# A change to a kernel

A Trainium2 kernel in Tile for eight cores. Each change is traced through the code before it is run; then its result is given, and at the end why.

## The inputs

From the reference program:

~~~python
kernel_name = 'mk_sandwich_d1_jaxref_r4_856e08'
~~~

The reference program's inputs, by name, type and shape, before any split over the cores:

~~~text
L0_attn_hidden_states: bfloat16 [4, 1024, 512]
L0_attn_W_in: bfloat16 [512, 2048]
L0_attn_b_in: bfloat16 [2048]
L0_attn_conv_w: bfloat16 [4, 1024]
L0_attn_conv_b: bfloat16 [1024]
L0_attn_W_x: bfloat16 [1024, 160]
L0_attn_W_dt: bfloat16 [128, 1024]
L0_attn_b_dt: bfloat16 [1024]
L0_attn_W_out: bfloat16 [1024, 512]
L0_attn_b_out: bfloat16 [512]
L0_attn_a_log: bfloat16 [1024, 16]
L0_attn_d_param: bfloat16 [1024]
L0_ffn_SU_ug: bfloat16 [512]
L0_ffn_SU_dp: bfloat16 [2048]
L0_ffn_Wscale_ug: bfloat16 [4096]
L0_ffn_Wscale_dp: bfloat16 [512]
L0_ffn_W_up: bfloat16 [2048, 512]
L0_ffn_W_gate: bfloat16 [2048, 512]
L0_ffn_W_down: bfloat16 [512, 2048]
~~~

## The kernel

This version passes the check below.

~~~python
import numpy as np
import ml_dtypes
from concourse import mybir
import concourse.bass as bass
AF = mybir.ActivationFunctionType
ALU = mybir.AluOpType
BF = mybir.dt.bfloat16
F32 = mybir.dt.float32
G = [list(range(8))]
W8 = ("core_a", "core_b", "hbm")
EPS = 1e-5
def input_shard_spec():
    return {
        "L0_attn_conv_w": (None, W8),
        "L0_attn_conv_b": (W8,),
        "L0_attn_W_x": (W8, None),
        "L0_attn_W_dt": (None, W8),
        "L0_attn_b_dt": (W8,),
        "L0_attn_a_log": (W8, None),
        "L0_attn_d_param": (W8,),
        "L0_ffn_W_up": (W8, None),
        "L0_ffn_W_gate": (W8, None),
        "L0_ffn_W_down": (W8, None),
        "L0_ffn_Wscale_dp": (W8,),
    }
def _had(n):
    h = np.array([[1.0]], dtype=np.float32)
    while h.shape[0] < n:
        h = np.block([[h, h], [h, -h]])
    return h
def kernel(tc, ins, outs):
    nc = tc.nc
    out = outs[0]
    I = {k.split("_", 2)[2]: v for k, v in ins.items()}
    x = I["hidden_states"]
    consts = np.zeros((128, 384), dtype=np.float32)
    consts[:, 0:128] = np.eye(128)
    consts[:, 128:256] = _had(128)
    consts[np.arange(128), 256 + np.arange(128) % 64] = 1.0
    consts[:, 320:384] = -consts[:, 256:320]
    table = nc.inline_tensor(consts.astype(ml_dtypes.bfloat16), name="consts")
    H4 = _had(4)
    H16 = _had(16)
    pid = nc.sync.partition_id()
    from contextlib import ExitStack
    with ExitStack() as es:
        cp = es.enter_context(tc.sbuf_pool(name="cp", bufs=1))
        wp = es.enter_context(tc.sbuf_pool(name="wp", bufs=2))
        psm = es.enter_context(tc.psum_pool(name="psm", bufs=2))
        psd = es.enter_context(tc.psum_pool(name="psd", bufs=2))
        psy = es.enter_context(tc.psum_pool(name="psy", bufs=1))
        dp = es.enter_context(tc.tile_pool(name="dp", bufs=2, space=bass.MemoryType.DRAM))
        def misc(name, dt=F32, n=512):
            return psm.tile([128, n], dt, name=name, tag="misc")
        cst = cp.tile([128, 384], BF, name="cst")
        nc.scalar.dma_start(out=cst[:], in_=table[:])
        ident, had, mask = cst[:, 0:128], cst[:, 128:256], cst[:, 256:320]
        xo = cp.tile([128, 4, 512], BF, name="xo")
        for b0, b1 in ((0, 1), (1, 4)):
            for h in range(2):
                nc.sync.dma_start(
                    out=xo[64 * h:64 * h + 64, b0:b1, :],
                    in_=x[b0:b1, bass.ds(pid * 64 + 512 * h, 64), :].rearrange("b q f -> q b f"),
                )
            if b0 == 0:
                wi = cp.tile([128, 4, 256], BF, name="wi")
                bi = cp.tile([128, 2], BF, name="bi")
                for g in range(2):
                    nc.sync.dma_start(
                        out=wi[:, :, 128 * g:128 * g + 128],
                        in_=I["W_in"][:, bass.ds(pid * 128 + 1024 * g, 128)].rearrange("(c p) d -> p c d", p=128),
                    )
                for g in range(2):
                    nc.sync.dma_start(out=bi[:, g:g + 1], in_=I["b_in"][bass.ds(pid * 128 + 1024 * g, 128)].rearrange("(p o) -> p o", o=1))
        wuwd = wp.tile([128, 4096], BF, name="wuwd", tag="og", bufs=1)
        wu = wuwd[:, 0:2048].rearrange("p (i f) -> p i f", i=4)
        wdn = wuwd[0:64, 2048:4096]
        wsd = cp.tile([64, 1], BF, name="wsd")
        nc.scalar.dma_start(out=wdn, in_=I["W_down"][:, :])
        nc.scalar.dma_start(out=wsd[:], in_=I["Wscale_dp"][:].rearrange("(p o) -> p o", o=1))
        vec = cp.tile([128, 7], BF, name="vec")
        nc.scalar.dma_start(out=vec[:, 0:4], in_=I["conv_w"][:, :].rearrange("k d -> d k"))
        for j, k in enumerate(("conv_b", "b_dt", "d_param")):
            nc.scalar.dma_start(out=vec[:, 4 + j:5 + j], in_=I[k][:].rearrange("(p o) -> p o", o=1))
        wx = cp.tile([128, 160], BF, name="wx")
        nc.scalar.dma_start(out=wx[:], in_=I["W_x"][:, :])
        wdt = cp.tile([128, 128], BF, name="wdt")
        nc.sync.dma_start(out=wdt[:], in_=I["W_dt"][:, :])
        alog = cp.tile([128, 16], BF, name="alog")
        nc.sync.dma_start(out=alog[:], in_=I["a_log"][:, :])
        wo = cp.tile([128, 8, 512], BF, name="wo")
        bo = cp.tile([1, 512], BF, name="bo")
        fv = cp.tile([128, 38], BF, name="fv")
        wug = [cp.tile([128, 8, 2, 256], BF, name=f"wug{c}") for c in range(4)]
        def late_loads_1():
            nc.sync.dma_start(out=fv[:, 36:38], in_=I["Wscale_ug"][bass.ds(pid * 256 + 2048, 256)].rearrange("(c p) -> p c", p=128))
            nc.sync.dma_start(out=fv[:, 0:4], in_=I["SU_ug"][:].rearrange("(c p) -> p c", p=128))
            nc.sync.dma_start(out=bo[:], in_=I["b_out"][:].rearrange("(o f) -> o f", o=1))
            for j in range(4):
                nc.sync.dma_start(out=wo[:, 2 * j:2 * j + 2, :], in_=I["W_out"][256 * j:256 * j + 256, :].rearrange("(c p) f -> p c f", p=128))
        def late_loads_2():
            for g, k in enumerate(("W_up", "W_gate")):
                nc.sync.dma_start(out=wu[:, 2 * g:2 * g + 2, :], in_=I[k][:, :].rearrange("(i p) f -> p i f", p=128))
            nc.sync.dma_start(out=fv[:, 4:20], in_=I["SU_dp"][:].rearrange("(c p) -> p c", p=128))
            nc.sync.dma_start(out=fv[:, 20:36], in_=I["Wscale_ug"][0:2048].rearrange("(c p) -> p c", p=128))
        nhalf = cp.tile([128, 4], F32, name="nhalf")
        nc.vector.memset(nhalf[:], -0.5)
        ones = cp.tile([1, 128], BF, name="ones")
        nc.vector.memset(ones[:], 1.0)
        hid = [cp.tile([128, 1027], BF, name=f"hid{i}") for i in range(2)]
        for hh in hid:
            nc.vector.memset(hh[:, 0:3], 0.0)
        pay = cp.tile([128, 256], BF, name="pay")
        nc.vector.memset(pay[:, 128:256], 0.0)
        vecf = cp.tile([128, 7], F32, name="vecf")
        diag = cp.tile([128, 5, 128], BF, name="diag")
        A = cp.tile([128, 16], F32, name="A")
        mean1 = cp.tile([128, 4], F32, name="mean1")
        nmean1 = cp.tile([128, 4], F32, name="nmean1")
        rstd1 = cp.tile([128, 4], F32, name="rstd1")
        S = {}
        W = {}
        def small(name, n=1):
            return wp.tile([128, n], F32, name=name, tag=name)
        def ln1_stats(b0, b1):
            v1 = small("v1", 4)
            for b in range(b0, b1):
                st = small("st", 6)
                mv = small("mv", 2)
                nc.vector.bn_stats(st[:], xo[:, b, :])
                nc.vector.bn_aggr(mv[:], st[:])
                nc.vector.tensor_copy(mean1[:, b:b + 1], mv[:, 0:1])
                nc.vector.tensor_scalar(v1[:, b:b + 1], mv[:, 1:2], EPS, None, ALU.add)
            nc.gpsimd.tensor_tensor(rstd1[:, b0:b1], v1[:, b0:b1], nhalf[:, b0:b1], ALU.pow)
            nc.vector.tensor_scalar(nmean1[:, b0:b1], mean1[:, b0:b1], -1.0, None, ALU.mult)
        def collective(key, outs_, sems=1):
            c = tc.collective(replica_groups=G, shared_outs=[t if isinstance(t, bass.AP) else t[:] for t in outs_], sems=sems, stream=key)
            S[key] = (c, c.__enter__())
            return S[key][1]
        def close(key):
            S.pop(key)[0].__exit__(None, None, None)
        def warm(k):
            pw = misc("pwarm")
            for _ in range(k):
                nc.tensor.matmul(pw[:, 0:384], ident, cst[:], start=True, stop=True)
        def a_norm(b):
            xn = wp.tile([128, 512], BF, name="xn", tag="xn", bufs=1)
            nc.vector.tensor_scalar(xn[:], xo[:, b, :], mean1[:, b:b + 1], rstd1[:, b:b + 1], ALU.subtract, ALU.mult)
            pt = psm.tile([128, 4, 128], BF, name="pt", tag="misc")
            for c in range(4):
                nc.tensor.transpose(pt[:, c, :], xn[:, 128 * c:128 * c + 128], ident)
            xt = wp.tile([128, 4, 128], BF, name="xt", tag="xt", bufs=1)
            nc.scalar.copy(xt[:], pt[:])
            S["xt", b] = xt
        def c1_ready(b):
            if b == 1:
                xg = wug[3][:].rearrange("p r g i -> p (r g i)").rearrange("p (r c q) -> p r c q", r=8, c=4)
            else:
                xg = wp.tile([128, 8, 4, 128], BF, name="xg", tag="xg", bufs=1)[:]
            S["xg", b] = xg
            collective("c1", [xg])
        def c1_go(b):
            cc, xg = S["c1"][1], S["xg", b]
            inc = cc.remote_dma_broadcast_einops(
                xg.rearrange("p r c q -> p r (c q)"), S.pop(("xt", b))[:].rearrange("p c q -> p (c q)"),
                remote_sem=cc.sems[0], repeat="R p f -> S p R f")
            cc.wait_inc(cc.sems[0], inc, acquire=[xg])
            close("c1")
        def a_hid(b):
            hd, xg = hid[b % 2], S["xg", b]
            for h in range(2):
                if h:
                    yield 1
                ph = misc("ph")
                for c in range(4):
                    nc.tensor.matmul(ph[:].rearrange("p (r q) -> p r q", r=8), wi[:, c, 0:128],
                                     xg[:, :, c, 64 * h:64 * h + 64], start=c == 0, stop=c == 3)
                nc.scalar.activation(hd[:, 3 + 512 * h:515 + 512 * h], ph[:], AF.Identity, bias=bi[:, 0:1])
        def a_conv(b):
            hd = hid[b % 2]
            cv = S["cv", b] = wp.tile([128, 8, 2, 64], BF, name="cv", tag="cv")
            pcs = []
            for h in range(2):
                pc = misc("pc")
                for k in range(4):
                    nc.tensor.matmul(pc[:], diag[:, k, :], hd[:, k + 512 * h:k + 512 * h + 512], start=k == 0, stop=k == 3)
                pcs.append(pc)
            yield 1
            for h, pc in enumerate(pcs):
                nc.scalar.activation(cv[:, :, h, :], pc[:].rearrange("p (s q) -> p s q", s=8), AF.Silu, bias=vec[:, 4:5])
        def a_gate(b):
            xg = S.pop(("xg", b))
            sg = S["sg", b] = wp.tile([128, 1024], BF, name="sg", tag="sg")
            for h in range(2):
                pg = misc("pg")
                for c in range(4):
                    nc.tensor.matmul(pg[:].rearrange("p (r q) -> p r q", r=8), wi[:, c, 128:256],
                                     xg[:, :, c, 64 * h:64 * h + 64], start=c == 0, stop=c == 3)
                nc.scalar.activation(sg[:, 512 * h:512 * h + 512], pg[:], AF.Silu, bias=bi[:, 1:2])
        def a_xp(b):
            xp = S["xp", b] = wp.tile([128, 8, 160], BF, name="xp", tag="xp", bufs=1)
            cvr = S["cv", b][:].rearrange("p s h q -> p s (h q)")
            for s0, s1 in ((0, 3), (3, 6), (6, 8)):
                if s0 == 6:
                    yield 1
                pp = misc("pp")
                for s in range(s0, s1):
                    nc.tensor.matmul(pp[:, 160 * (s - s0):160 * (s - s0) + 160], cvr[:, s, :], wx[:], start=True, stop=True)
                src, dst = pp[:, 0:160 * (s1 - s0)], xp[:, s0:s1, :].rearrange("p s f -> p (s f)")
                if b == 0 and s0 == 3:
                    nc.vector.tensor_copy(dst, src)
                else:
                    nc.scalar.copy(dst, src)
        def c2_ready(b):
            S["xr", b] = wp.tile([128, 8, 160], BF, name="xr", tag="xr", bufs=1)
            collective("c2", [S["xr", b]])
        def c2_go(b):
            cc, xr = S["c2"][1], S["xr", b]
            inc = cc.remote_dma_broadcast_einops(xr[:], S.pop(("xp", b))[:], remote_sem=cc.sems[0], rearrange="R p S f -> S p R f")
            cc.wait_inc(cc.sems[0], inc, acquire=[xr[:]])
            close("c2")
        def a_red(b):
            xr = S.pop(("xr", b))
            pr = misc("pr")
            for r in range(8):
                nc.tensor.matmul(pr[:, 0:128], xr[:, r, 0:128], ident, start=r == 0, stop=r == 7)
            for r in range(8):
                nc.tensor.matmul(pr[0:16, 128:256], xr[:, r, 144:160], ident, start=r == 0, stop=r == 7)
            for r in range(8):
                nc.tensor.matmul(pr[:, 256:272], ident, xr[:, r, 128:144], start=r == 0, stop=r == 7)
            yield 1
            nc.scalar.copy(pay[:, 0:128], pr[:, 0:128])
            nc.scalar.copy(pay[0:16, 128:256], pr[0:16, 128:256])
            bm = wp.tile([128, 16], BF, name="bm", tag="bm", bufs=1)
            nc.scalar.copy(bm[:], pr[:, 256:272])
            yield 1
            bd = S["bd", b] = wp.tile([128, 16, 64], BF, name="bd", tag="xp", bufs=1)
            nc.vector.tensor_tensor(bd[:], bm[:, :, None].to_broadcast([128, 16, 64]),
                                    mask[:, None, :].to_broadcast([128, 16, 64]), ALU.mult)
        def c3a_ready(b):
            S["pyg", b] = wp.tile([128, 8, 256], BF, name="pyg", tag="pyg", bufs=1)
            collective("c3a", [S["pyg", b]])
        def c3a_go(b):
            cc, pyg = S["c3a"][1], S["pyg", b]
            inc = cc.remote_dma_broadcast_einops(pyg[:], pay[:], remote_sem=cc.sems[0], repeat="R p f -> S p R f")
            cc.wait_inc(cc.sems[0], inc, acquire=[pyg[:]])
            close("c3a")
        def c3b_ready(b, j0=0, j1=2):
            S["bdg", b] = S.get(("bdg", b), []) + [wp.tile([128, 8, 8, 64], BF, name="bdg", tag="bdg", bufs=3) for _ in range(j0, j1)]
            collective("c3b", S["bdg", b][j0:j1])
        def c3b_go(b, j0=0, j1=2):
            cc, bdg, bd = S["c3b"][1], S["bdg", b], S["bd", b]
            inc = 0
            for j in range(j0, j1):
                inc += cc.remote_dma_broadcast_einops(
                    bdg[j][:].rearrange("p r n t -> p r (n t)"), bd[:, 8 * j:8 * j + 8, :].rearrange("p n t -> p (n t)"),
                    remote_sem=cc.sems[0], repeat="R p f -> S p R f")
            cc.wait_inc(cc.sems[0], inc, acquire=[t[:] for t in bdg[j0:j1]])
            close("c3b")
        def a_cd(b):
            pyg = S["pyg", b]
            cd = S["cd", b] = dp.tile([16, 1024], BF, name="cd", tag="cd")
            for h in range(2):
                nc.sync.dma_start(
                    out=cd[:, 512 * h:512 * h + 512].rearrange("n (r q) -> n r q", r=8),
                    in_=pyg[0:16, :, 128 + 64 * h:192 + 64 * h])
        def a_cb(b, j):
            t = S["cb", b, j] = wp.tile([128, 2, 1024], BF, name="cb", tag="cb", bufs=4)
            nc.sync.dma_start(
                out=t[:].rearrange("p n t -> p (n t)"),
                in_=S["cd", b][2 * j:2 * j + 2, :].rearrange("n t -> (n t)").rearrange("(o f) -> o f", o=1).to_broadcast([128, 2048]))
        def a_delta(b):
            pyg = S["pyg", b]
            dl = S["dl", b] = wp.tile([128, 1024], F32, name="dl", tag="dl")
            pds = []
            for h in range(2):
                if h and b > 1:
                    yield 1
                pd = misc("pd")
                nc.tensor.matmul(pd[:].rearrange("p (r q) -> p r q", r=8), wdt[:], pyg[:, :, 64 * h:64 * h + 64], start=True, stop=True)
                pds.append(pd)
            for h in range(2):
                nc.scalar.activation(dl[:, 512 * h:512 * h + 512], pds[h][:], AF.Softplus, bias=vec[:, 5:6])
        def a_dx(b):
            dx = S["dx", b] = wp.tile([128, 8, 2, 64], BF, name="dx", tag="yg", bufs=1)
            (nc.vector if b < 2 else nc.gpsimd).tensor_tensor(dx[:].rearrange("p r h q -> p h r q"), S["dl", b][:].rearrange("p (h r q) -> p h r q", h=2, r=8),
                                    S["cv", b][:].rearrange("p r h q -> p h r q"), ALU.mult)
        def a_dxt(b):
            px = psm.tile([128, 8, 128], BF, name="px", tag="misc")
            dxr = S.pop(("dx", b))[:].rearrange("p r h q -> p r (h q)")
            for r in range(8):
                nc.tensor.transpose(px[:, r, :], dxr[:, r, :], ident)
            dxt = S["dxt", b] = wp.tile([128, 8, 128], BF, name="dxt", tag="dxt")
            if b == 0:
                nc.vector.tensor_copy(dxt[:], px[:])
            else:
                nc.scalar.copy(dxt[:], px[:])
        def p_up_scale():
            wsg = cp.tile([128, 2], F32, name="wsg")
            nc.vector.tensor_scalar(wsg[:], fv[:, 36:38], float(512 ** -0.5), None, ALU.mult)
            for i in range(2):
                nc.vector.tensor_scalar(wu[:, 2 + i, :], wu[:, 2 + i, :], wsg[:, i:i + 1], None, ALU.mult)
        def p_up_t():
            wos = S["wos"] = wp.tile([128, 4, 2, 256], BF, name="wos", tag="act", bufs=1)
            for c in range(4):
                pw = psm.tile([128, 4, 128], BF, name="pw", tag="misc")
                for i in range(4):
                    nc.tensor.transpose(pw[:, i, :], wu[:, i, 128 * c:128 * c + 128], ident)
                nc.scalar.copy(wos[:, c].rearrange("p g i -> p (g i)"), pw[:].rearrange("p i f -> p (i f)"))
                if c == 1:
                    yield 1
        def c6_ready(j):
            collective(f"c6{j % 2}", [wug[j]])
        def c6_go(j):
            cc = S[f"c6{j % 2}"][1]
            inc = cc.remote_dma_broadcast_einops(
                wug[j][:].rearrange("p r g i -> p r (g i)"), S["wos"][:, j].rearrange("p g i -> p (g i)"),
                remote_sem=cc.sems[0], repeat="R p f -> S p R f")
            cc.wait_inc(cc.sems[0], inc, acquire=[wug[j][:]])
            close(f"c6{j % 2}")
            if j == 3:
                S.pop("wos")
        def p_dn_scale():
            wsf = cp.tile([64, 1], F32, name="wsf")
            nc.vector.tensor_copy(wsf[:], wsd[:])
            nc.vector.tensor_scalar(wdn, wdn, wsf[:, 0:1], None, ALU.mult)
        def p_dn_had(j):
            if j == 0:
                S["bb"] = wp.tile([128, 4, 4, 64], BF, name="bb", tag="fo", bufs=1)
            pw = psm.tile([128, 2, 4, 64], F32, name="pw2", tag="misc")
            for k1 in range(2):
                for c2 in range(4):
                    for c1 in range(4):
                        nc.tensor.matmul(pw[:, k1, c2, :], wdn[:, 128 * (4 * c1 + c2):128 * (4 * c1 + c2) + 128],
                                         cst[0:64, 256:320] if H4[2 * j + k1, c1] > 0 else cst[0:64, 320:384], start=c1 == 0, stop=c1 == 3)
            nc.scalar.copy(S["bb"][:, 2 * j:2 * j + 2].rearrange("p k c o -> p (k c o)"), pw[:].rearrange("p k c o -> p (k c o)"))
        def p_dn_h():
            rsc = cp.tile([128, 16], F32, name="rsc")
            nc.vector.tensor_tensor(rsc[:], fv[:, 4:20], fv[:, 20:36], ALU.mult)
            nc.vector.tensor_scalar(rsc[:], rsc[:], float(2.0 ** -10), None, ALU.mult)
            nhad = wp.tile([128, 512], BF, name="nhad", tag="jk", bufs=1)[:, 0:128]
            nc.vector.tensor_scalar(nhad, had, -1.0, None, ALU.mult)
            yield 1
            wdo = S["wdo"] = wp.tile([128, 16, 64], BF, name="wdo", tag="x1", bufs=2)
            bb = S.pop("bb")
            for h in range(2):
                ph = psm.tile([128, 2, 4, 64], F32, name="phd", tag="misc")
                for k2 in range(2):
                    for c2 in range(4):
                        nc.tensor.matmul(ph[:, k2], had if H4[2 * h + k2, c2] > 0 else nhad, bb[:, :, c2, :], start=c2 == 0, stop=c2 == 3)
                nc.vector.tensor_tensor(wdo[:].rearrange("p (a b) o -> p b a o", a=4)[:, 2 * h:2 * h + 2], ph[:],
                                        rsc[:].rearrange("p (a b) -> p b a", a=4)[:, 2 * h:2 * h + 2, :, None].to_broadcast([128, 2, 4, 64]), ALU.mult)
        def c7_ready():
            W["wdg"] = cp.tile([128, 8, 16, 64], BF, name="wdg")
            collective("c7", [W["wdg"]])
        def c7_go():
            cc, wdg = S["c7"][1], W["wdg"]
            inc = cc.remote_dma_broadcast_einops(
                wdg[:].rearrange("p r c o -> p r (c o)"), S.pop("wdo")[:].rearrange("p c o -> p (c o)"),
                remote_sem=cc.sems[0], repeat="R p f -> S p R f")
            cc.wait_inc(cc.sems[0], inc, acquire=[wdg[:]])
            close("c7")
        def p_hsu():
            suf = cp.tile([128, 8], F32, name="suf")
            nc.vector.tensor_copy(suf[:, 0:4], fv[:, 0:4])
            nc.vector.tensor_scalar(suf[:, 4:8], fv[:, 0:4], -1.0, None, ALU.mult)
            hsu = W["hsu"] = cp.tile([128, 8, 128], BF, name="hsu")
            for j in range(8):
                nc.vector.tensor_scalar(hsu[:, j, :], had, suf[:, j:j + 1], None, ALU.mult)
        ws = cp.tile([128, 8], F32, name="ws")
        def p_wo_sum():
            for j in range(4):
                nc.vector.tensor_reduce(ws[:, 2 * j:2 * j + 2], wo[:, 2 * j:2 * j + 2, :], mybir.AxisListType.X, ALU.add)
        def p_wo():
            nc.vector.tensor_scalar(ws[:], ws[:], 1.0 / 512, None, ALU.mult)
            bs = cp.tile([1, 1], F32, name="bs")
            nc.vector.tensor_reduce(bs[:], bo[:], mybir.AxisListType.X, ALU.add)
            nc.vector.tensor_scalar(bs[:], bs[:], 1.0 / 512, None, ALU.mult)
            nc.vector.tensor_scalar(bo[:], bo[:], bs[:, 0:1], None, ALU.subtract)
            for r in range(8):
                nc.vector.tensor_scalar(wo[:, r, :], wo[:, r, :], ws[:, r:r + 1], None, ALU.subtract)
                if r % 3 == 2:
                    yield 1
        def rstd_of(ss, tag, lag):
            ve = small(tag + "e")
            rs = small(tag + "r")
            if lag:
                yield 1
            nc.vector.tensor_scalar(ve[:], ss[:], 1.0 / 512, EPS, ALU.mult, ALU.add)
            yield 1
            nc.gpsimd.tensor_tensor(rs[:], ve[:], nhalf[:, 0:1], ALU.pow)
            if lag:
                yield 1
            return rs
        def c4_ready(b):
            S["yr", b] = wp.tile([128, 8, 128], BF, name="yr", tag="yr", bufs=1)
            collective("c4", [S["yr", b]])
        def c4_go(b):
            cc, yr = S["c4"][1], S["yr", b]
            inc = cc.remote_dma_broadcast_einops(yr[:], S.pop(("yg", b))[:], remote_sem=cc.sems[0], rearrange="R p S f -> S p R f")
            cc.wait_inc(cc.sems[0], inc, acquire=[yr[:]])
            close("c4")
        def f_mid(b):
            yr = S.pop(("yr", b))
            po = misc("po")
            nc.tensor.matmul(po[:], ones[:], bo[:], start=True, stop=False)
            for r in range(8):
                nc.tensor.matmul(po[:], yr[:, r, :], wo[:, r, :], start=False, stop=r == 7)
                if r == 3:
                    yield 1
            yield 1
            jk = wp.tile([128, 512], BF, name="jk", tag="jk", bufs=1)
            ss = small("ss2")
            nc.scalar.activation(jk[:], po[:], AF.Square, accum_out=ss[:])
            x1 = S["x1", b] = wp.tile([128, 512], F32, name="x1", tag="x1", bufs=2)
            nc.scalar.copy(x1[:], po[:])
            rs2 = yield from rstd_of(ss, "l2", b < 2)
            nc.vector.scalar_tensor_tensor(x1[:], x1[:], rs2[:, 0:1], xo[:, b, :], ALU.mult, ALU.add)
            yield 1
            jk = wp.tile([128, 512], BF, name="jk", tag="jk", bufs=1)
            ss = small("ss3")
            nc.scalar.activation(jk[:], x1[:], AF.Square, bias=nmean1[:, b:b + 1], accum_out=ss[:])
            rs3 = yield from rstd_of(ss, "l3", b < 2)
            xm = wp.tile([128, 512], BF, name="xm", tag="xn", bufs=1)
            nc.vector.tensor_scalar(xm[:], x1[:], mean1[:, b:b + 1], rs3[:, 0:1], ALU.subtract, ALU.mult)
            yield 1
            pt = psm.tile([128, 4, 128], BF, name="pt2", tag="misc")
            for c in range(4):
                nc.tensor.transpose(pt[:, c, :], xm[:, 128 * c:128 * c + 128], ident)
            xt = wp.tile([128, 4, 128], BF, name="xt2", tag="xt", bufs=1)
            nc.scalar.copy(xt[:], pt[:])
            yield 1
            ph = misc("phx")
            for k in range(4):
                for c in range(4):
                    nc.tensor.matmul(ph[:, 128 * k:128 * k + 128], W["hsu"][:, c + (0 if H4[k, c] > 0 else 4), :],
                                     xt[:, c, :], start=c == 0, stop=c == 3)
            hx = S["hx", b] = wp.tile([128, 4, 128], BF, name="hx", tag="hx", bufs=1)
            nc.scalar.copy(hx[:], ph[:].rearrange("p (k q) -> p k q", k=4))
            S["act", b] = wp.tile([128, 16, 128], BF, name="act", tag="act", bufs=1)
        def proj(b, g, grp, pq=None):
            pq = misc("pq") if pq is None else pq
            for j in range(4):
                ch = 4 * grp + j
                for c in range(4):
                    nc.tensor.matmul(pq[:, 128 * j:128 * j + 128],
                                     wug[c][:, ch // 2, g, 128 * (ch % 2):128 * (ch % 2) + 128],
                                     S["hx", b][:, c, :], start=c == 0, stop=c == 3)
            return pq
        def f_gate(b, grp):
            pq = proj(b, 1, grp)
            sf = S["sf", b, grp] = wp.tile([128, 512], BF, name="sf", tag="sf")[:]
            nc.scalar.activation(sf, pq[:], AF.Silu)
        def f_up(b, grp):
            pq = proj(b, 0, grp)
            yield 1
            nc.vector.tensor_tensor(S["act", b][:, 4 * grp:4 * grp + 4, :].rearrange("p c q -> p (c q)"), pq[:],
                                    S.pop(("sf", b, grp)), ALU.mult)
        def f_down(b):
            act = S.pop(("act", b))
            pf = misc("pf")
            for c in range(16):
                nc.tensor.matmul(pf[:].rearrange("p (r o) -> p r o", r=8), act[:, c, :], W["wdg"][:, :, c, :], start=c == 0, stop=c == 15)
                if c % 4 == 3:
                    yield 1
            fo = wp.tile([128, 512], F32, name="fo", tag="fo", bufs=1)
            src = pf
            if b < 3:
                nc.scalar.copy(fo[:], pf[:])
                src = fo
            yield 1
            st = small("st", 6)
            mv = small("mv", 2)
            nc.vector.bn_stats(st[:], src[:])
            nc.vector.bn_aggr(mv[:], st[:])
            ve = small("l4e")
            rs = small("l4r")
            nc.vector.tensor_scalar(ve[:], mv[:, 1:2], EPS, None, ALU.add)
            yield 1
            nc.gpsimd.tensor_tensor(rs[:], ve[:], nhalf[:, 0:1], ALU.pow)
            nc.vector.tensor_scalar(fo[:], src[:], mv[:, 0:1], rs[:, 0:1], ALU.subtract, ALU.mult)
            ob = S["ob", b] = wp.tile([128, 512], BF, name="ob", tag="ob", bufs=1)
            (nc.vector if b > 1 else nc.gpsimd).tensor_tensor(ob[:], fo[:], S.pop(("x1", b))[:], ALU.add)
        def c5_ready(b):
            S["og", b] = wp.tile([128, 8, 512], BF, name="og", tag="og", bufs=1)
            collective("c5", [S["og", b]])
        def c5_go(b):
            cc, og = S["c5"][1], S["og", b]
            inc = cc.remote_dma_broadcast_einops(og[:], S.pop(("ob", b))[:], remote_sem=cc.sems[0], repeat="R p f -> S p R f")
            cc.wait_inc(cc.sems[0], inc, acquire=[og[:]])
            close("c5")
        def f_store(b):
            og = S.pop(("og", b))
            for h in range(2):
                nc.sync.dma_start(
                    out=out[b, 512 * h:512 * h + 512, :].rearrange("(r q) f -> q r f", r=8),
                    in_=og[64 * h:64 * h + 64, :, :])
        def s_exp(g):
            b, n = divmod(g, 16)
            da = S["da", g] = wp.tile([128, 1024], F32, name="da", tag="da", bufs=4)
            nc.scalar.activation(da[:], S["dl", b][:], AF.Exp, scale=A[:, n:n + 1])
        def s_dbx(g):
            b, n = divmod(g, 16)
            pb = S["pb", g] = psd.tile([128, 1024], F32, name="pb", tag="pb")
            dxt, bdg = S["dxt", b], S["bdg", b]
            for r in range(8):
                for h in range(2):
                    nc.tensor.matmul(pb[:, 512 * h + 64 * r:512 * h + 64 * r + 64],
                                     dxt[64 * h:64 * h + 64, r, :], bdg[n // 8][64 * h:64 * h + 64, r, n % 8, :], start=True, stop=True)
        def s_scan(g):
            hs = S["hs", g] = wp.tile([128, 1024], BF, name="hs", tag="hs", bufs=3)
            nc.vector.tensor_tensor_scan(hs[:], S.pop(("da", g))[:], S.pop(("pb", g))[:], 0.0, ALU.mult, ALU.add)
        def s_hc(g, eng):
            b, n = divmod(g, 16)
            hc = S["hc", g] = wp.tile([128, 1024], BF, name="hc", tag="hc", bufs=3)
            eng.tensor_tensor(hc[:], S.pop(("hs", g))[:], S["cb", b, n // 2][:, n % 2, :], ALU.mult)
        def s_sum(g):
            b, n = divmod(g, 16)
            if n == 0:
                ya = S["ya"] = psy.tile([128, 1024], F32, name="ya", tag="ya")
                for h in range(2):
                    nc.tensor.matmul(ya[:, 512 * h:512 * h + 512].rearrange("p (s q) -> p s q", s=8), diag[:, 4, :],
                                     S["cv", b][:, :, h, :], start=True, stop=False)
            hc = S.pop(("hc", g))
            for h in range(2):
                nc.tensor.matmul(S["ya"][:, 512 * h:512 * h + 512], ident, hc[:, 512 * h:512 * h + 512], start=False, stop=n == 15)
        def s_yg(b):
            yg = S["yg", b] = wp.tile([128, 8, 128], BF, name="yg", tag="yg", bufs=1)
            nc.vector.tensor_tensor(yg[:].rearrange("p s (h q) -> p h s q", h=2),
                                    S.pop("ya")[:].rearrange("p (h s q) -> p h s q", h=2, s=8),
                                    S["sg", b][:].rearrange("p (h s q) -> p h s q", h=2, s=8), ALU.mult)
        ET = mybir.EngineType
        with tc.manual_schedule(engines={ET.PE, ET.Activation, ET.DVE, ET.Pool, ET.SP}):
            late_loads_1()
            ln1_stats(0, 1)
            a_norm(0)
            c1_ready(0)
            nc.scalar.activation(A[:], alog[:], AF.Exp)
            tiny = cp.tile([128, 1], F32, name="tiny")
            nc.scalar.activation(tiny[:], A[:, 0:1], AF.Silu)
            c1_go(0)
            p_dn_scale()
            p_dn_had(0)
            nc.vector.tensor_copy(vecf[:], vec[:])
            for j in range(5):
                nc.vector.tensor_scalar(diag[:, j, :], ident, vecf[:, (0, 1, 2, 3, 6)[j]:(1, 2, 3, 4, 7)[j]], None, ALU.mult)
            nc.vector.tensor_scalar(A[:], A[:], -1.0, None, ALU.mult)
            ln1_stats(1, 4)
            warm(10)
            list(a_hid(0))
            late_loads_2()
            c2_ready(0)
            list(a_conv(0))
            list(a_xp(0))
            c2_go(0)
            a_gate(0)
            p_wo_sum()
            c3a_ready(0)
            red = a_red(0)
            next(red)
            list(red)
            list(p_wo())
            warm(7)
            c3a_go(0)
            c3b_ready(0, 0, 1)
            c3b_go(0, 0, 1)
            a_cd(0)
            list(a_delta(0))
            p_hsu()
            s_exp(0)
            a_dx(0)
            a_dxt(0)
            s_exp(1)
            s_exp(2)
            for j in range(4):
                a_cb(0, j)
            s_dbx(0)
            a_norm(1)
            c1_ready(1)
            c1_go(1)
            c3b_ready(0, 1, 2)
            nc.gpsimd.tensor_copy(tiny[:], S["dxt", 0][:, 0, 0:1])
            c3b_go(0, 1, 2)
            p_up_scale()
            side = {}
            def at(g, f, *a):
                side.setdefault(g, []).append((f, a))
            def run(g):
                todo = sorted(side.pop(g, []), key=lambda e: 0 if e[1] is None else 1 if e[0].__name__.endswith("_go") else 2)
                while todo:
                    f, a = todo.pop(0)
                    it = f if a is None else f(*a)
                    if it is not None:
                        k = next(it, 0)
                        if k:
                            side.setdefault(g + k, []).append((it, None))
            def now(f, *a):
                it = f(*a)
                if it is not None:
                    for _ in it:
                        pass
            at(0, p_up_t)
            for j in range(4):
                at((0, 11, 24, 29)[j], c6_ready, j)
                at((1, 12, 25, 30)[j], c6_go, j)
            at(0, a_hid, 1)
            at(2, a_conv, 1)
            at(3, a_xp, 1)
            at(3, c2_ready, 1)
            at(4, c2_go, 1)
            at(5, a_gate, 1)
            at(6, a_red, 1)
            at(6, c3a_ready, 1)
            at(7, c3a_go, 1)
            at(8, c3b_ready, 1)
            at(9, c3b_go, 1)
            at(9, a_cd, 1)
            at(9, a_delta, 1)
            at(10, a_dx, 1)
            at(11, a_dxt, 1)
            at(7, p_dn_had, 1)
            at(8, p_dn_h)
            at(26, c7_ready)
            at(27, c7_go)
            at(5, a_norm, 2)
            at(5, c1_ready, 2)
            at(6, c1_go, 2)
            at(9, a_hid, 2)
            at(12, a_conv, 2)
            at(14, a_xp, 2)
            at(15, c2_ready, 2)
            at(16, c2_go, 2)
            for b in (2, 3):
                o = 16 * (b - 1)
                at(o + 2, a_red, b)
                at(o + 3, a_gate, b)
                at(o + 3, c3a_ready, b)
                at(o + 4, c3a_go, b)
                at(o + 6, a_cd, b)
                at(o + 6, a_delta, b)
                at(o + 7, c3b_ready, b)
                at(o + 8, c3b_go, b)
                at(o + 9, a_dx, b)
                at(o + 11, a_dxt, b)
                if b == 2:
                    at(o + 4, a_norm, 3)
                    at(o + 4, c1_ready, 3)
                    at(o + 5, c1_go, 3)
                    at(o + 8, a_hid, 3)
                    at(o + 12, a_conv, 3)
                    at(o + 14, a_xp, 3)
                    at(o + 15, c2_ready, 3)
                    at(o + 16, c2_go, 3)
            for b in range(4):
                for j in range(4, 8):
                    at(16 * b + 2 * j - 7, a_cb, b, j)
                if b < 3:
                    for j in range(4):
                        at(16 * b + 12 + j, a_cb, b + 1, j)
            for b in range(3):
                f = 16 * b + 16
                at(f + 1, c4_ready, b)
                at(f + 2, s_yg, b)
                at(f + 3, c4_go, b)
                at(f + 5, f_mid, b)
                gates, ups, down, c5 = {
                    0: ((20, 20, 25, 25), (21, 23, 26, 27), 28, 35),
                    1: ((17, 17, 20, 20), (18, 19, 21, 22), 23, 29),
                    2: ((13, 13, None, None), (13, 14, None, None), None, None),
                }[b]
                for grp in range(4):
                    if gates[grp]:
                        at(f + gates[grp], f_gate, b, grp)
                    if ups[grp]:
                        at(f + ups[grp], f_up, b, grp)
                if down:
                    at(f + down, f_down, b)
                    at(f + c5, c5_ready, b)
                    at(f + c5 + 1, c5_go, b)
                    at(f + c5 + 4, f_store, b)
            for g in range(64):
                if g + 1 < 64:
                    s_dbx(g + 1)
                s_scan(g)
                if 2 < g < 63:
                    s_sum(g - 3)
                if g == 62:
                    s_sum(60)
                if g == 63:
                    s_sum(61)
                if g == 63:
                    s_hc(g, nc.vector)
                run(g)
                if g + 3 < 64:
                    s_exp(g + 3)
                if g < 63:
                    s_hc(g, nc.gpsimd)
            s_sum(62)
            s_sum(63)
            c4_ready(3)
            s_yg(3)
            c4_go(3)
            while side:
                run(min(side))
            for grp in (2, 3):
                f_gate(2, grp)
            for grp in (2, 3):
                now(f_up, 2, grp)
            mid = f_mid(3)
            next(mid)
            next(mid)
            dn = f_down(2)
            for _ in range(4):
                next(dn)
            for _ in range(4):
                next(mid)
            next(dn)
            next(mid)
            c5_ready(2)
            for _ in dn:
                pass
            c5_go(2)
            f_store(2)
            for _ in mid:
                pass
            pgs = []
            for j in range(2):
                pg2 = psd.tile([128, 2, 512], F32, name="pg2", tag="pb")
                for k in range(2):
                    proj(3, 1, 2 * j + k, pg2[:, k])
                sf2 = wp.tile([128, 2, 512], BF, name="sf2", tag="hc", bufs=3)
                nc.scalar.activation(sf2[:], pg2[:], AF.Silu)
                pgs.append(sf2)
            for grp in range(4):
                S["sf", 3, grp] = pgs[grp // 2][:, grp % 2]
                now(f_up, 3, grp)
            og = wp.tile([128, 8, 512], BF, name="og", tag="og", bufs=1)
            last = tc.collective(replica_groups=G, shared_outs=[og[:]], sems=2, stream="c5")
            cc = last.__enter__()
            now(f_down, 3)
            ob = S.pop(("ob", 3))
            incs = [cc.remote_dma_broadcast_einops(og[:, :, 256 * h:256 * h + 256], ob[:, 256 * h:256 * h + 256],
                                                   remote_sem=cc.sems[h], repeat="R p f -> S p R f") for h in range(2)]
            for h in range(2):
                cc.wait_inc(cc.sems[h], incs[h], acquire=[og[:, :, 256 * h:256 * h + 256]])
            last.__exit__(None, None, None)
            for f in range(2):
                for h in range(2):
                    nc.sync.dma_start(
                        out=out[3, 512 * h:512 * h + 512, 256 * f:256 * f + 256].rearrange("(r q) f -> q r f", r=8),
                        in_=og[64 * h:64 * h + 64, :, 256 * f:256 * f + 256])
~~~

## The check

Each version is built for the chip and then run in the instruction-level simulator with its race detector on. The run must end, and the outputs must be finite and agree with the reference within bounds. A version can fail by a data race, a semaphore race, a deadlock, NaN or inf, wrong values, a read of memory that it has not written, or a refusal by the build. The simulator fills memory that was never written with NaN and refuses most reads of bytes that still belong to an earlier tile. Tile gives a tile its slot at its first write; tiles of one tag take their slots in the order in which the code first writes them, while other ready work may be reordered; a deadlock over slots is found when the kernel is built.

## Change 1, to the kernel above

~~~diff
--- before.py
+++ after.py
@@ -560,10 +560,13 @@
             next(red)
             list(red)
             list(p_wo())
-            warm(7)
+            a_norm(1)
+            warm(5)
             c3a_go(0)
             c3b_ready(0, 0, 1)
             c3b_go(0, 0, 1)
+            c1_ready(1)
+            c1_go(1)
             a_cd(0)
             list(a_delta(0))
             p_hsu()
@@ -575,9 +578,6 @@
             for j in range(4):
                 a_cb(0, j)
             s_dbx(0)
-            a_norm(1)
-            c1_ready(1)
-            c1_go(1)
             c3b_ready(0, 1, 2)
             nc.gpsimd.tensor_copy(tiny[:], S["dxt", 0][:, 0, 0:1])
             c3b_go(0, 1, 2)
@@ -603,28 +603,28 @@
             for j in range(4):
                 at((0, 11, 24, 29)[j], c6_ready, j)
                 at((1, 12, 25, 30)[j], c6_go, j)
-            at(0, a_hid, 1)
-            at(2, a_conv, 1)
-            at(3, a_xp, 1)
-            at(3, c2_ready, 1)
-            at(4, c2_go, 1)
-            at(5, a_gate, 1)
-            at(6, a_red, 1)
-            at(6, c3a_ready, 1)
-            at(7, c3a_go, 1)
-            at(8, c3b_ready, 1)
-            at(9, c3b_go, 1)
-            at(9, a_cd, 1)
-            at(9, a_delta, 1)
-            at(10, a_dx, 1)
-            at(11, a_dxt, 1)
-            at(7, p_dn_had, 1)
-            at(8, p_dn_h)
+            at(2, a_hid, 1)
+            at(4, a_conv, 1)
+            at(5, a_xp, 1)
+            at(5, c2_ready, 1)
+            at(6, c2_go, 1)
+            at(7, a_gate, 1)
+            at(8, a_red, 1)
+            at(8, c3a_ready, 1)
+            at(9, c3a_go, 1)
+            at(10, c3b_ready, 1)
+            at(11, c3b_go, 1)
+            at(11, a_cd, 1)
+            at(11, a_delta, 1)
+            at(12, a_dx, 1)
+            at(13, a_dxt, 1)
+            at(1, p_dn_had, 1)
+            at(2, p_dn_h)
             at(26, c7_ready)
             at(27, c7_go)
-            at(5, a_norm, 2)
-            at(5, c1_ready, 2)
-            at(6, c1_go, 2)
+            at(3, a_norm, 2)
+            at(3, c1_ready, 2)
+            at(4, c1_go, 2)
             at(9, a_hid, 2)
             at(12, a_conv, 2)
             at(14, a_xp, 2)
~~~

### Trace

1. The diff, hunk by hunk.
- Hunk 1: `warm(7)` becomes `a_norm(1)` plus `warm(5)`. `c1_ready(1)`/`c1_go(1)` now follow `c3b_go(0, 0, 1)`. Touched: tags `xn`, `xt`, `misc`, buffer `wug[3]`, stream `c1`.
- Hunk 2: the old `a_norm(1)`, `c1_ready(1)`, `c1_go(1)` after `s_dbx(0)` are removed.
- Hunk 3: block 1's side work from `a_hid` to `a_dxt` moves two steps later; `p_dn_had(1)` goes 7→1 and `p_dn_h` 8→2; `a_norm(2)`/`c1_ready(2)` go 5→3 and `c1_go(2)` 6→4.

2. Are `a_norm(1)`'s inputs written at its new place? It reads `xo[:, 1, :]` (second load pair), `mean1` and `rstd1`. `ln1_stats(1, 4)` stands before `warm(10)`, so columns 1 to 3 are written long before. `xn` and `xt` have one slot each. The earlier `xt` left through `c1_go(0)`, already emitted and closed. `pt` takes a `misc` slot after `pr`, whose last readers are the copies ending with `bm`, emitted by `list(red)`. No later instruction has to free it.

3. `c1_ready(1)` uses `wug[3]` as `xg`. Nothing writes `wug[3]` before it; `c6_go(3)` comes at step 30. The readers are `a_hid(1)` at steps 2 and 3 and `a_gate(1)` at step 7, all before `c6_ready(3)` at 29. The send needs `xt` from `a_norm(1)`, which depends on no later collective. The c3b collective is closed before c1 opens, and c1 closes before `c3b_ready(0, 1, 2)`. Every core runs the same order, so no cross-core cycle appears.

4. Removed waits: the old place followed `s_dbx(0)`. `c3b_ready(0, 1, 2)` and the `tiny` copy remain there, and `tiny` reads `dxt` of block 0, written by `a_dxt(0)` above it. Nothing depended on `a_norm(1)` sitting there.

5. Hand run of `run(g)`; resumed generators come first, then `_go`, then the rest.
- g=0: `p_up_t` (chunks 0, 1), `c6_ready(0)`.
- g=1: `p_up_t` rest, `c6_go(0)`, `p_dn_had(1)`, `a_cb(0,4)`.
- g=2: `a_hid(1)` first half, `p_dn_h` up to its yield.
- g=3: `a_hid` rest, `p_dn_h` rest, then `a_norm(2)`, `c1_ready(2)`, `a_cb(0,5)`.
- g=4: `c1_go(2)`, then `a_conv(1)` matmuls.
- g=5: `a_conv` activations, `a_xp(1)`, `c2_ready(1)`.
- g=6: `a_xp` rest, `c2_go(1)`.
- g=7: `a_gate(1)`.
- g=8: `a_red(1)`, `c3a_ready(1)`.
- g=9: `pay` copies, `c3a_go(1)`, `a_hid(2)`.
- g=10: `bd` written, `a_hid(2)` rest, `c3b_ready(1)`.
- g=11: `c3b_go(1)`, then `c6_ready(1)`, `a_cd`, `a_delta`.
- g=12: `c6_go(1)`, `a_dx(1)`, `a_conv(2)`.
- g=13: `a_conv(2)` activations, then `a_dxt(1)`.
Each send follows its producer: `xp` complete at 6, `pay` at 9, `bd` at 10. No two collectives are nested.

6. Could the two `misc` slots deadlock? `a_conv` keeps both `pc` tiles across its yield. After `a_conv(1)` at g=4 nothing more allocates `misc` before g=5 resumes with the activations. After `a_conv(2)` at g=12 the same holds: `a_cb` and `a_dx` use no PSUM, and the newly adjacent `px` of `a_dxt(1)` at 13 comes behind the resumed generator. `pr` is held from 8 to 9 and only `c3a_ready` follows it at 8. `p_dn_h`'s yield comes before its `phd` tiles. The question closes on the sort key `0 if e[1] is None`.

7. Is `c1_ready(2)` at 3 too early? Block 2's `xg` takes the tag slot of block 0, last read by `a_gate(0)` before the loop. It is not the buffer of block 1, which `a_gate(1)` still reads at 7. Stream c1 is reused while `wug[3]` has a pending reader, so could c1(2)'s increments meet c1(1)'s wait? `cc.wait_inc` for c1(1) precedes `close("c1")`, and c1(2) opens afterwards; moreover PE has taken `a_hid(1)`'s data already at g=2. The kernel has the same shape in c3b: `bdg[0]` is read by later `s_dbx` calls after the second c3b opened. The collective's internals are not printed, but nothing visible couples the two.

8. Single-slot tags. `xt` for block 2 is written at 3, after `c1_go(1)`. `xr(1)` opens at 5 after `a_red(0)`. `xp`/`bd` alternate: bd(0) sent before the loop, xp(1) at 5, bd(1) at 10, sent at 11, xp(2) at 14. `pyg(1)` opens at 8 after `a_cd(0)` and `a_delta(0)`. The fourth `bdg` at 10 takes the slot of bdg(0)[0], whose last read is `s_dbx(7)`, emitted at g=6. `dx(1)` in `yg` is used at 13, before `s_yg(0)` at 18. `hid[0]` is rewritten at 9, after `a_conv(0)`.

9. Deadlines for block 1. `s_exp(16)` is emitted at the end of g=13; `dl` is written at 11. `s_dbx(16)` is emitted at g=15; `dxt` is at 13 and `bdg` at 11. `a_cb(1, 0)` is at 12; `cd` is at 11. `s_sum(16)`, at g=19, needs `cv(1)`, written at 5. cv(2) at 13 takes cv(0)'s slot, last read by `s_sum(0)` at g=3. All names exist before use.

10. `p_dn_had(1)` and `p_dn_h` early: `bb` was created by `p_dn_had(0)`, and `p_dn_h` at 3 reads both halves, the second written at 1. `fv[:, 4:36]` comes from `late_loads_2()`, emitted much earlier. `nhad` (tag `jk`) and `wdo` (tag `x1`, two slots) precede `f_mid(0)` at 21; `wdo` stays until `c7_go` at 27 with the second slot for x1(0). x1(1) comes after step 37. No cycle.

11. Values do not change: the same operations run on the same data, and `warm` results are never read. The riskiest access is the earlier reuse of stream c1 by block 2 while `wug[3]` is still to be read; the separate `xg` slot and c1(1)'s own `wait_inc` before its `close` cover it. The forecast is a pass.

Verdict before the run: it passes the check (chance of passing: 86 in 100).

### Result

The version passed the check.

## Why change 1 passed

A near version deadlocked:

~~~text
concourse.bass_interp.DeadlockException: Deadlock detected!
Tile cb_786 (needed by I-787, InstDMACopy from kernel.py::269) is waiting for a slot of tag 'cb' (without tag= or offset=, a tile's tag is its name) of pool 'wp' (bufs=4); all of that tag's slots are held by cb_465, cb_467, cb_602, cb_693.
Tile pt_733 (needed by I-734, InstMatmult from kernel.py::151) is waiting for a slot of tag 'misc' of pool 'psm' (bufs=2); all of that tag's slots are held by pc_721, pc_726.
If the tiles on a line above must be live at the same time, raise bufs= for their tag or give some of them another tag.
[cut]
~~~

From that version to this one:

~~~diff
--- before.py
+++ after.py
@@ -623,7 +623,7 @@
             at(26, c7_ready)
             at(27, c7_go)
-            at(4, a_norm, 2)
-            at(4, c1_ready, 2)
-            at(5, c1_go, 2)
+            at(3, a_norm, 2)
+            at(3, c1_ready, 2)
+            at(4, c1_go, 2)
             at(9, a_hid, 2)
             at(12, a_conv, 2)
~~~

The place most easily broken is the `misc` tag, which has `bufs=2`. `a_conv(1)` at g=4 fills both slots with `pc` tiles. Their only readers, the two `AF.Silu` activations, come after `yield 1`, at g=5. Any `misc` tile that code writes in between must wait for activations written behind it.

The line that keeps this right is `at(3, a_norm, 2)`. At g=3 the resumed `a_hid(1)` and `p_dn_h` go first, each with its `misc` readers in the same piece. Then `a_norm(2)` writes `pt` and copies it out. At g=4 the only side work is `c1_go(2)`, which uses no PSUM, and `a_conv(1)`; the main loop's `s_dbx` takes tag `pb` of another pool. At g=5 the resumed activations sort first and free both slots.

The near version had `at(4, a_norm, 2)`. Both entries have sort key 2 and `a_conv` is registered first, so `pt` comes after both `pc` tiles. The message says so: `pt_733` waits for `misc`, held by `pc_721` and `pc_726`. Its `nc.scalar.copy(xt[:], pt[:])` stands ahead of the freeing activations on the same engine, whose order `manual_schedule` takes from the code, so the wait is circular. The `cb_786` line is likely a consequence. The slot limit comes from the message, the order from the code.

On a chip. No chip run of this version is shown, and a pass in the simulator leaves that open.

The trace in hindsight. The forecast was right. Step 6 decided it: nothing else takes `misc` between `a_conv(1)` at g=4 and the activations at g=5. The listing in step 5 supplies the places; it leaves out the `a_cb` entries at g=5, 7, 12 and 13, which take no `misc` tile.

Step 7 is false in "PE has taken `a_hid(1)`'s data already at g=2": only the h=0 half is emitted there, and h=1 comes at g=3, still ahead of `c1_ready(2)`. Steps 7 and 11 also name `wait_inc` as cover ("c1(1)'s own `wait_inc` before its `close` cover it"); by default it holds no engine itself. The later reads of the acquired `wug[3]` wait, and block 2 writes a separate `xg` slot. The pass settles the `c1` reuse for the simulator only.

To carry over. When moving side work under a manual schedule, list for each step which generator yields while holding every slot of a PSUM tag, and check that no other tile of that tag is written before its readers resume.
